# A change to a kernel

A Trainium2 kernel in raw Bass. Each change is traced through the code before it is run; then its result is given, and at the end why.

## The inputs

From the reference program:

~~~python
kernel_name = 'mk_decoder_postln_d1_seqx_r8_1b9ce9'
~~~

The reference program's inputs, by name, type and shape:

~~~text
x: float32 [32, 64, 512]
ctx_4096: float32 [32, 64, 512]
mask_BxSxS2_ff1: float32 [32, 64, 64]
L0_attn_Wq: float32 [512, 512]
L0_attn_bq: float32 [512]
L0_attn_Wk: float32 [512, 512]
L0_attn_bk: float32 [512]
L0_attn_Wv: float32 [512, 512]
L0_attn_bv: float32 [512]
L0_attn_Wo: float32 [512, 512]
L0_attn_bo: float32 [512]
L0_xattn_wq: float32 [512, 4096]
L0_xattn_wk: float32 [512, 1024]
L0_xattn_wv: float32 [512, 1024]
L0_xattn_wo: float32 [4096, 512]
L0_ffn_gate_w: float32 [16, 512]
L0_ffn_bias: float32 [16]
L0_ffn_Wg: float32 [16, 256, 512]
L0_ffn_Wu: float32 [16, 256, 512]
L0_ffn_Wd: float32 [16, 512, 256]
L0_ffn_Sg: float32 [256, 512]
L0_ffn_Su: float32 [256, 512]
L0_ffn_Sd: float32 [512, 256]
~~~

## The kernel

This version passes the check below. Parts that the changes do not touch are left out, as marked.

~~~python
import concourse.bass as bass
from concourse import mybir
from contextlib import ExitStack
F32, F16, U32 = mybir.dt.float32, mybir.dt.float16, mybir.dt.uint32
ALU, ACT, AX = mybir.AluOpType, mybir.ActivationFunctionType, mybir.AxisListType
B, S, D = 32, 64, 512
T = B * S
P = 128
NT = T // P
TQ = 4
NQ = NT // TQ
QT = TQ * P
# ... lines 13 to 17 left out
NE, TOPK, FI = 16, 4, 256
IB = FI // P
ST = 256
SH = ST // P
PICKS = T * TOPK
NTILES = -(-((PICKS + NE * (ST - 1)) // ST) // 2) * 2
COLS = (NTILES + 2) * SH
DUMMY = 4 * SH
# ... lines 26 to 30 left out
class Timeline:
    def __init__(self, sem, body, rounds, post=(), steps=NQ):
        self.sem, self.body, self.rounds, self.post, self.steps = sem, list(body), rounds, list(post), steps
# ... lines 34 to 37 left out
    def start(self, eng):
        eng.sem_inc(self.sem, len(self.body))
    def mark(self, instruction, name, step):
        order = self.post if step.i is None else self.body
        key = name if step.i is None else (step.q, name)
        assert order[self.cursor] == key, (order[self.cursor], key)
        self.cursor = (self.cursor + 1) % len(order)
        instruction.then_inc(self.sem, 1)
    def value(self, name, step, back=0):
        n = len(self.body)
        if step.i is None:
            if back == 0:
                return (self.rounds + 1) * n + self.post_index[name] + 1
            return self.rounds * n + self.index[(self.steps - back, name)] + 1
        q = step.q - back
        if q >= 0:
            return step.i * n + n + self.index[(q, name)] + 1
        return step.i * n + self.index[(q + self.steps, name)] + 1
class Step:
    def __init__(self, i, q):
        self.i, self.q = i, q
def events(per_step, extra=(), steps=NQ):
    out = []
    for q in range(steps):
        for name in per_step:
            out.append((q, name))
            for qq, after, names in extra:
                if qq == q and after == name:
                    out += [(q, x) for x in names]
# ... lines 67 to 73 stand in the diff
            return where.enter_context(nc.sbuf_tensor(name, shape, dt))
        def sem(name):
            return top.enter_context(nc.semaphore(name))
        bank = [top.enter_context(nc.psum_tensor(f"bank{n}", [P, 512], F32)) for n in range(8)]
        acc = sb("acc", [P, NT, D])
# ... lines 79 to 83 left out
        eps = sb("eps", [P, 1])
# ... lines 85 to 92 left out
        def met(eng):
            eng.sem_inc(s_met, 1)
        def split_on_pool(pool, chain, raw, hi, lo, scale=None):
# ... lines 96 to 106 left out
        def layernorm(tag, last, prefetch=None, prepare=None):
            with ExitStack() as ctx:
# ... lines 109 to 111 left out
                s_out = [sem(f"{tag}_s_out{j}") for j in range(TQ)] if last else None
                order = [f"norm{j}" for j in range(TQ)] + ([] if last else [f"lo{j}" for j in range(TQ)])
                DV = Timeline(sem(f"{tag}_dve"), [(0, n) for n in order], NQ)
                AC = Timeline(sem(f"{tag}_act"), [(0, f"{w}{j}") for j in range(TQ) for w in ("hi", "back")], NQ)
                PE = Timeline(sem(f"{tag}_pe"), [(0, f"turn{j}") for j in range(TQ)], NQ)
# ... lines 117 to 145 left out
                def _(act):
                    act.wait_ge(s_ag, NT)
                    act.activation(rstd[:, :, :], mv[:, :, 1:2], ACT.Sqrt, bias=eps[:, :]).then_inc(s_sq, 1)
                    if last:
                        return
                    AC.start(act)
                    with act.Fori(0, NQ) as i:
                        r = Step(i, 0)
                        for j in range(TQ):
                            act.wait_ge(PE.sem, PE.value(f"turn{j}", r))
                            AC.mark(act.activation(xh[:, :, bass.ds(i * QT + j * P, P)],
                                                   bank[j][:, :].rearrange("p (k t) -> p k t", k=KD), ACT.Copy), f"hi{j}", r)
                            AC.mark(act.activation(acc[:, i * TQ + j, :], xn[j][:, :], ACT.Copy), f"back{j}", r)
                @block.gpsimd
                def _(pool):
                    if prepare:
                        prepare(pool)
                @block.sync
                def _(sp):
                    if prefetch:
                        prefetch(sp)
                    if last:
                        for j in range(TQ):
                            sp.sem_inc(s_out[j], 16)
                        with sp.Fori(0, NQ) as i:
                            r = Step(i, 0)
                            for j in range(TQ):
                                sp.wait_ge(DV.sem, DV.value(f"norm{j}", r))
                                met(sp)
                                sp.dma_start(out[bass.ds(i * QT + j * P, P), :], xn[j][:, :]).then_inc(s_out[j], 16)
                        for j in range(TQ):
                            sp.wait_ge(s_out[j], 16 * (NQ + 1))
                @block.tensor
                def _(pe):
                    if last:
                        return
                    PE.start(pe)
                    with pe.Fori(0, NQ) as i:
                        r = Step(i, 0)
                        for j in range(TQ):
                            pe.wait_ge(DV.sem, DV.value(f"norm{j}", r))
                            pe.wait_ge(DV.sem, before(DV, f"lo{j}", r))
                            for k in range(KD):
                                mm = pe.transpose(bank[j][:, k * P:(k + 1) * P], xn[j][:, k * P:(k + 1) * P], ident[:, :])
                            PE.mark(mm, f"turn{j}", r)
# ... lines 191 to 197 left out
        def self_attention(prefetch_ctx):
            NG, FW = H1 // HG, 3 * P
            with ExitStack() as ctx:
                def b(name, shape, dt=F32):
                    return sb("sa_" + name, shape, dt, ctx)
# ... lines 203 to 219 left out
                SB, PTB, PVB = [bank[2], bank[3]], [bank[4], bank[5]], bank[6]
# ... lines 221 to 292 left out
                    def load(n):
                        src = views[n // NQ][0].rearrange("(k p) t -> p k t", p=P)
                        q = n % NQ
                        pool.dma_start(stage[n % 2][:, :, :], src[:, :, q * QT:(q + 1) * QT]).then_inc(s_stage[n % 2], 16)
# ... lines 297 to 463 left out
                                dve.wait_ge(AC.sem, AC.value("wfh", st))
# ... lines 465 to 474 left out
                            dve.wait_ge(DV.sem, DV.value("sum", st))
# ... lines 476 to 509 left out
                        pe.wait_ge(DV.sem, DV.value("no", st, 1))
# ... lines 511 to 522 left out
                        pe.wait_ge(DV.sem, DV.value("no", st))
# ... lines 524 to 577 left out
        def cross_attention():
            NG = HKV
            FW = GQ * HD2 + 2 * HD2
            with ExitStack() as ctx:
                def b(name, shape, dt=F32):
                    return sb("xa_" + name, shape, dt, ctx)
# ... lines 584 to 587 left out
                NR = 1 + GQ
# ... lines 589 to 599 left out
                SB, PTB, PVB = [bank[2], bank[3]], [bank[4], bank[5]], [bank[6], bank[7]]
# ... lines 601 to 815 left out
                                dve.wait_ge(AC.sem, AC.value("wfh", st))
# ... lines 817 to 827 left out
                            dve.wait_ge(DV.sem, DV.value("sum", st))
# ... lines 829 to 834 left out
                def _(pe):
# ... lines 836 to 868 left out
                    def scores(st, h):
                        pe.wait_ge(DV.sem, DV.value(f"mn{h}", st, 1))
                        pe.wait_ge(DV.sem, DV.value(f"l{NR - 1}", st))
                        for bb in range(2 * TQ):
                            pair = "p a s -> p (a s)"
                            mm = three_pass(pe, SB[h][:, 64 * bb:64 * bb + 64],
# ... lines 875 to 877 left out
                    with pe.Fori(0, NG) as i:
                        for q in range(NQ):
# ... lines 880 to 892 left out
                            for t in range(TQ):
                                tk = slice(q * QT + t * P, q * QT + (t + 1) * P)
                                mm = three_pass(pe, o[:, t * P:(t + 1) * P],
# ... lines 896 to 907 left out
        def shared_weights(m):
            s_w, s_c, s_ch = sem("se_w"), sem("se_c"), sem("se_chain")
            def prefetch(sp):
                sp.dma_start(blocks(raw_front, KD)(2 * FI), egu[NE * D:, :].rearrange("(k p) n -> p k n", p=P)).then_inc(s_w, 16)
                sp.dma_start(blocks(raw_out, IB)(D), ed[NE * FI:, :].rearrange("(k p) n -> p k n", p=P)).then_inc(s_w, 16)
# ... lines 913 to 922 stand in the diff
                for raw, hi, lo, n in ((raw_front, front_h, front_l, KD * 2 * FI), (raw_out, out_h, out_l, IB * D)):
                    split_on_pool(pool, chain, raw[:, 0:n], hi[:, 0:n], lo[:, 0:n], WS)
            return prefetch, prepare
        class MoeBuffers:
            pass
        def moe_buffers(where):
            def b(name, shape, dt=F32):
                return sb("moe_" + name, shape, dt, where)
# ... lines 931 to 937 left out
            m.rows = [b(f"rows{p}", [P, SH, 2 * D], F16) for p in range(2)]
            m.xth = [b(f"xth{p}", [P, KD, ST], F16) for p in range(2)]
            m.xtl = [b(f"xtl{p}", [P, KD, ST], F16) for p in range(2)]
# ... lines 941 to 947 stand in the diff
            m.w4 = b("w4", [P, NT, TOPK])
            return m
        def expert_weights(sp, m, tile, par, s_rf, s_ro, front=True, outer=True):
            e = sp.value_load(m.owner[0:1, bass.ds(tile, 1)], min_val=0, max_val=NE - 1)
            if front:
                sp.dma_start(m.raw_f[par].rearrange("p (k n) -> p k n", k=KD),
                             egu[bass.ds(e * D, D), :].rearrange("(k p) n -> p k n", p=P)).then_inc(s_rf, 16)
            if outer:
                sp.dma_start(m.raw_o[par].rearrange("p (k n) -> p k n", k=IB),
                             ed[bass.ds(e * FI, FI), :].rearrange("(k p) n -> p k n", p=P)).then_inc(s_ro, 16)
        def gather_rows(pool, m, columns, par, s_rows):
            for h in range(SH):
                pool.indirect_dma_start(m.rows[par][:, h, :], None, xs[:, :],
                                        bass.IndirectOffsetOnAxis(columns[h], 0)).then_inc(s_rows, 16)
        def turn_rows(pe, m, par):
            for part in range(2):
                for h in range(SH):
                    for k in range(KD):
                        c = (k % 2) * ST + h * P
                        mm = pe.matmul(bank[4 + 2 * part + k // 2][:, c:c + P],
# ... lines 968 to 970 left out
        def turned(m, par, part, half):
            dst = (m.xth, m.xtl)[part][par][:, 2 * half:2 * half + 2, :]
            return dst, bank[4 + 2 * part + half][:, :].rearrange("p (k t) -> p k t", k=2)
        def route_and_shared(m):
            with ExitStack() as ctx:
                def b(name, shape, dt=F32):
                    return sb("ro_" + name, shape, dt, ctx)
                gh, gl = b("gh", [P, KD, NE], F16), b("gl", [P, KD, NE], F16)
                raw, bi, io, lim, bel = m.gate, m.bias, m.count, m.limits, m.below
# ... lines 980 to 984 left out
                chosen = b("chosen", [P, NT, NE], F16)
                before = b("before", [P, NT + 1, NE])
                more, till, start, end = b("more", [P, NE, T // ST]), b("till", [P, NE]), b("start", [P, NE]), b("end", [P, NE])
                prior, past, own = b("prior", [P, NE, NE]), b("past", [1, NTILES + 2, NE]), b("own", [1, NTILES + 2])
                slotf, col, row = b("slotf", [P, TOPK, NT]), b("col", [P, TOPK, NT]), b("row", [P, TOPK, NT])
# ... lines 990 to 996 stand in the diff
                zh, zl = b("zh", [P, IB, QT], F16), b("zl", [P, IB, QT], F16)
                wf_h, wf_l = (blocks(w, KD)(2 * FI) for w in (front_h, front_l))
                wo_h, wo_l = (blocks(w, IB)(D) for w in (out_h, out_l))
                s_g, s_v, s_x, s_rows, s_w = (sem("ro_" + n) for n in ("g", "v", "x", "rows", "w"))
                N0 = Step(None, 0)
                def quad(name, q, n):
                    return [f"{name}{q}.{k}" for k in range(n)]
                def place(*n):
# ... lines 1005 to 1022 stand in the diff
                @block.sync
                def _(sp):
                    for q in range(NQ):
                        rows = xs[q * QT:(q + 1) * QT, :].rearrange("(t p) n -> p t n", p=P)
                        wait(sp, AC, f"th{q}")
                        sp.dma_start(rows[:, :, 0:D], th[:, :, :]).then_inc(s_x, 16)
                        wait(sp, PO, f"tl{q}")
# ... lines 1030 to 1040 stand in the diff
                    chain(pool.tensor_copy(m.identh[:, :], ident[:, :]))
                    def low_tokens(q):
                        wait(pool, AC, f"th{q}")
# ... lines 1044 to 1073 stand in the diff
                    low_parts(3)
                    pool.wait_ge(s_rows, 16 * SH)
                @block.scalar
                def _(act):
                    def high_tokens(q):
                        if q:
# ... lines 1080 to 1087 stand in the diff
                            AC.mark(act.activation(sgl[:, n, :], bank[2 + 2 * n][:, :], ACT.Silu, scale=1 / WS), f"si{q}.{n}", N0)
                            wait(act, DV, f"z{q}.{n}")
                            if q:
                                wait(act, PE, f"y{q - 1}.3")
                            AC.mark(act.activation(zh[:, n, :], z[:, n, :], ACT.Copy), f"zh{q}.{n}", N0)
                    high_tokens(0)
                    wait(act, PE, "logits")
                    AC.mark(act.activation(sg[:, :, :].rearrange("p t e -> p (t e)"), bank[0][:, 0:NT * NE], ACT.Exp,
# ... lines 1096 to 1105 stand in the diff
                    wait(act, PE, "turn")
                    for half in range(2):
                        dst, src = turned(m, 0, 0, half)
                        AC.mark(act.activation(dst, src, ACT.Copy), f"xh{half}", N0)
                @block.vector
                def _(dve):
# ... lines 1112 to 1116 left out
                    def product(q, n):
                        wait(dve, AC, f"si{q}.{n}")
                        if q:
                            wait(dve, PO, f"zl{q - 1}.{n}")
                        DV.mark(dve.scalar_tensor_tensor(z[:, n, :], bank[3 + 2 * n][:, :], OS / WS, sgl[:, n, :],
                                                         ALU.mult, ALU.mult), f"z{q}.{n}", N0)
# ... lines 1123 to 1141 stand in the diff
                            DV.mark(dve.scalar_tensor_tensor(acc[:, q * TQ + t, :], bank[6 + t % 2][:, :], 1 / (WS * OS),
                                                             acc[:, q * TQ + t, :], ALU.mult, ALU.add), f"y{q}.{t}", N0)
                    tall = [P, NT, NE]
                    dve.tensor_scalar(gh[:, :, :], raw[:, :, :], WS, None, ALU.mult).then_inc(s_g, 1)
# ... lines 1146 to 1148 left out
                    wait(dve, AC, "sig")
# ... lines 1150 to 1169 left out
                    DV.mark(dve.tensor_tensor(chosen[:, :, :], where[:, 0, :, :], where[:, 1, :, :], ALU.add), "chosen", N0)
# ... lines 1171 to 1174 left out
                    wait(dve, PE, "counts")
# ... lines 1176 to 1199 left out
                    def floor_of_quotient(out, x, d):
                        then(dve.tensor_scalar(out, x, 1 / d, -(d - 1) / (2 * d), ALU.mult, ALU.add))
                        then(dve.tensor_scalar(out, out, ROUND, None, ALU.add))
                        then(dve.tensor_scalar(out, out, ROUND, None, ALU.subtract))
                    floor_of_quotient(col[:, :, :], slotf[:, :, :], P)
                    DV.mark(dve.scalar_tensor_tensor(row[:, :, :].rearrange("p j t -> p (j t)"), col[:, :, :].rearrange("p j t -> p (j t)"),
# ... lines 1206 to 1224 stand in the diff
                    floor_of_quotient(turn_no[:, :], filled[:, :], T)
                    dve.tensor_tensor(empty[:, :], empty[:, :], m.spare[:, DUMMY:], ALU.mult)
                    dve.tensor_copy(m.to[:, 0:DUMMY], m.spare[:, 0:DUMMY])
                    then(dve.scalar_tensor_tensor(turn_no[:, :], turn_no[:, :], -float(T), filled[:, :], ALU.mult, ALU.add))
                    dve.tensor_tensor(m.to[:, DUMMY:], empty[:, :], filled[:, :], ALU.add)
                    DV.mark(dve.tensor_copy(m.list[:, :], turn_no[:, :]), "list", N0)
                    add(2)
                    wait(dve, AC, "wfh")
# ... lines 1233 to 1236 left out
                    for half in range(2):
                        dst, src = turned(m, 0, 1, half)
                        DV.mark(dve.tensor_copy(dst, src), f"xl{half}", N0)
                    add(3)
                @block.tensor
# ... lines 1242 to 1253 stand in the diff
                        for n in blocks_of:
                            if q:
                                wait(pe, DV, f"z{q - 1}.{n}")
                            for u in range(2):
                                c = u * FI + n * P
                                mm = three_pass(pe, bank[2 + 2 * n + u][:, :],
                                                [(wf_h[:, k, c:c + P], wf_l[:, k, c:c + P], xh[:, k, tok], xl[:, k, tok])
                                                 for k in range(KD)])
                            PE.mark(mm, f"gu{q}.{n}", N0)
                    def back(q):
                        wait(pe, PO, f"zl{q}.1")
# ... lines 1265 to 1274 left out
                    wait(pe, DV, "split")
                    for t in range(NT):
                        tok = slice(t * P, (t + 1) * P)
                        mm = three_pass(pe, bank[0][:, t * NE:(t + 1) * NE],
                                        [(xh[:, k, tok], xl[:, k, tok], gh[:, k, :], gl[:, k, :]) for k in range(KD)])
                    PE.mark(mm, "logits", N0)
                    front(0)
                    wait(pe, DV, "chosen")
# ... lines 1283 to 1290 stand in the diff
                    front(2, [0])
                    place_picks(4, 5)
                    front(2, [1])
# ... lines 1294 to 1296 left out
                    pe.wait_ge(s_rows, 16 * SH)
                    wait(pe, DV, "z3.1")
# ... lines 1299 to 1301 left out
        def experts(m):
            NR, U = NTILES // 2, 2
            with ExitStack() as ctx:
                def b(name, shape, dt=F32):
                    return sb("mo_" + name, shape, dt, ctx)
                sg, z = b("sg", [P, IB, ST]), b("z", [P, IB, ST])
                zh = [b(f"zh{j}", [P, IB, ST], F16) for j in range(2)]
                zl = [b(f"zl{j}", [P, IB, ST], F16) for j in range(2)]
# ... lines 1310 to 1312 left out
                s_rf, s_ro, s_rows, s_yo = ([sem(f"mo_{n}{j}") for j in range(2)] for n in ("rf", "ro", "rows", "yo"))
                PE = Timeline(sem("mo_pe"), events(["gu0", "gu1", "turn", "y0", "y1"], steps=U), NR, ["y0", "y1"], U)
                AC = Timeline(sem("mo_act"), events(["woh", "si0", "wfh", "si1", "xh0", "xh1", "y0"], steps=U), NR, ["y0"], U)
                DV = Timeline(sem("mo_dve"), events(["z0", "wol", "wfl", "z1", "xl0", "xl1", "y1"], steps=U), NR, ["y1"], U)
                PO = Timeline(sem("mo_pool"), events(["to", "cols", "zh0", "zl0", "zh1", "zl1"], steps=U), NR, ["to0", "to1"], U)
                wf = [[w.rearrange("p (k n) -> p k n", k=KD) for w in (m.wf_h[p], m.wf_l[p])] for p in range(2)]
                wo = [[w.rearrange("p (k n) -> p k n", k=IB) for w in (m.wo_h[p], m.wo_l[p])] for p in range(2)]
# ... lines 1320 to 1328 stand in the diff
                            sp.wait_ge(DV.sem, DV.value("wfl", st, 1))
                            met(sp)
                            expert_weights(sp, m, tile, q, s_rf[q], None, outer=False)
# ... lines 1332 to 1334 left out
                    for j in range(2):
                        sp.wait_ge(s_rf[j], 16 * (NR + 1))
                        sp.wait_ge(s_ro[j], 16 * (NR + 1))
                @block.gpsimd
                def _(pool):
                    s_zero = sem("mo_zero")
                    pool.memset(zh[1][:], 0.0)
                    pool.memset(zl[1][:], 0.0).then_inc(s_zero, 1)
# ... lines 1343 to 1349 left out
                    def store(st, par, first, evacuated):
                        pool.wait_ge(s_yo[par], (st.i if st.i is not None else NR) * (16 * SH) + 16 * SH)
                        met(pool)
                        name = "to" if st.i is not None else f"to{par}"
                        PO.mark(pool.tensor_copy(rows_to[par][:, :], m.to[:, bass.ds(first, SH)]), name, st)
                        pool.wait_ge(PO.sem, PO.value(name, st))
                        pool.wait_ge(AC.sem, AC.value("y0", st, evacuated))
                        pool.wait_ge(DV.sem, DV.value("y1", st, evacuated))
                        met(pool)
                        scatter(par, rows_to[par])
# ... lines 1360 to 1363 left out
                    with pool.Fori(0, NR) as i:
                        for q in range(U):
# ... lines 1366 to 1370 left out
                            pool.wait_ge(PO.sem, PO.value("cols", st))
# ... lines 1372 to 1415 left out
                def _(dve):
# ... lines 1417 to 1421 left out
                    with dve.Fori(0, NR) as i:
                        for q in range(U):
# ... lines 1424 to 1432 left out
                            dve.wait_ge(AC.sem, AC.value("wfh", st))
# ... lines 1434 to 1436 left out
                            for half in range(2):
                                dst, src = turned(m, nx, 1, half)
# ... lines 1439 to 1442 left out
                def _(pe):
                    PE.start(pe)
                    def back_out(st):
                        par = (st.q + 1) % 2
                        pe.wait_ge(PO.sem, PO.value("zl1", st, 1))
# ... lines 1448 to 1456 left out
                    with pe.Fori(0, NR) as i:
                        for q in range(U):
                            st, nx = Step(i, q), (q + 1) % 2
                            pe.wait_ge(DV.sem, DV.value("xl1", st, 1))
                            pe.wait_ge(AC.sem, AC.value("xh1", st, 1))
                            for n in range(IB):
                                pe.wait_ge(DV.sem, DV.value(f"z{n}", st, 1))
                                for u in range(2):
                                    c = u * FI + n * P
                                    mm = three_pass(pe, bank[n][:, u * ST:(u + 1) * ST],
# ... lines 1467 to 1469 left out
                            pe.wait_ge(s_rows[nx], i * (16 * SH) + 16 * SH)
# ... lines 1471 to 1473 left out
        def combine_and_normalise(m):
            with ExitStack() as ctx:
                rows = [sb(f"co_rows{q}", [P, TOPK, D], F32, ctx) for q in range(TQ)]
# ... lines 1477 to 1556 stand in the diff
                for dst, src in loads:
                    sp.dma_start(dst, src).then_inc(s_w, 16)
            def prepare(pool):
# ... lines 1560 to 1562 left out
                pool.wait_ge(s_w, 16 * len(loads))
# ... lines 1564 to 1585 left out
        with ExitStack() as held:
            shared = moe_buffers(held)
# ... lines 1588 to 1591 left out
def kernel(**inputs):
# ... lines 1593 to 1598 left out
    inv = (np.float32(1.0) / np.power(np.float32(10000.0), np.arange(0, HD2, 2, dtype=np.float32) / np.float32(HD2))).astype(np.float32)
# ... lines 1600 to 1602 left out
    arrays = {
# ... lines 1604 to 1617 left out
        "causal": np.where(np.arange(S)[None, :] <= pos[:, None], np.float32(BIG), np.float32(-1e30)).astype(np.float32),
        "cosT": np.concatenate([cos, cos]).astype(np.float32),
        "sinT": np.concatenate([-sin, sin]).astype(np.float32),
# ... lines 1621 to 1627 stand in the diff
        "ones": np.ones((P, P), np.float16),
        "lower": np.triu(np.ones((P, P), np.float16), 1),
    }
# ... lines 1631 to 1642 left out
~~~

## The check

Each version is built for the chip and then run in the instruction-level simulator with its race detector on. The run must end, and the outputs must be finite and agree with the reference within bounds. A version can fail by a data race, a semaphore race, a deadlock, NaN or inf, wrong values, a read of memory that it has not written, or a refusal by the build. The simulator fills memory that was never written with NaN and refuses most reads of bytes that still belong to an earlier tile.

## Change 1, to the kernel above

~~~diff
--- before.py
+++ after.py
@@ -67,7 +67,7 @@
     return out
 def build(nc, x, xT, cT, maskf, wqT, bq, wkT, bk, wvT, bv, woT, bo, xwq, xwk, xwv, xwo,
           gwT, gbias, egu, ed, causal, cosT, sinT, parity, eye,
-          iota, pickno, spare, limits, below, ones, lower, xs, ys, out):
+          iota, tileno, partno, spare, limits, below, ones, lower, xs, ys, out):
     top = ExitStack()
     with top:
         def sb(name, shape, dt=F32, where=top):
@@ -913,10 +913,10 @@
                 sp.dma_start(m.gate[:, :, :], gwT.rearrange("(k p) n -> p k n", p=P)).then_inc(s_c, 16)
                 sp.dma_start(m.bias[:, :], gbias.rearrange("(a n) -> a n", a=1).to_broadcast([P, NE])).then_inc(s_c, 16)
                 sp.dma_start(m.below[:, :, :], below).then_inc(s_c, 16)
-                for dst, src in ((m.count, iota), (m.pick_no, pickno), (m.limits, limits), (m.spare, spare), (m.ones, ones),
+                for dst, src in ((m.count, iota), (m.tile_no, tileno), (m.part_no, partno), (m.limits, limits), (m.spare, spare), (m.ones, ones),
                                  (m.lower, lower)):
                     sp.dma_start(dst[:, :], src).then_inc(s_c, 16)
-                sp.wait_ge(s_c, 16 * 9)
+                sp.wait_ge(s_c, 16 * 10)
             def prepare(pool):
                 chain = chained(pool, s_ch)
                 pool.wait_ge(s_w, 32)
@@ -941,7 +941,8 @@
             m.identh = b("identh", [P, P], F16)
             m.list = b("list", [P, COLS], U32)
             m.gate, m.bias, m.count = b("gate", [P, KD, NE]), b("bias", [P, NE]), b("count", [P, P])
-            m.pick_no, m.limits, m.spare = b("pick_no", [P, TOPK * NT]), b("limits", [P, T // ST]), b("spare", [P, COLS + DUMMY])
+            m.limits, m.spare = b("limits", [P, T // ST]), b("spare", [P, COLS + DUMMY])
+            m.tile_no, m.part_no = b("tile_no", [P, TOPK * NT]), b("part_no", [P, 1])
             m.below, m.ones, m.lower = b("below", [P, NE, NE]), b("ones", [P, P], F16), b("lower", [P, P], F16)
             m.owner = b("owner", [1, NTILES + 2], U32)
             m.to = b("to", [P, COLS + DUMMY], U32)
@@ -990,7 +991,8 @@
                 filled, empty, turn_no = b("filled", [P, COLS]), b("empty", [P, COLS]), b("turn_no", [P, COLS])
                 NR = 8
                 PLACES = TOPK * NT // NR
-                at_row, at_col = ([b(f"{w}{n}", [P, NR, c]) for n in range(2)] for w, c in (("at_row", P), ("at_col", COLS)))
+                at_row, at_col, part_at, tile_at = ([b(f"{w}{n}", [P, NR, c], F16) for n in range(2)] for w, c in
+                                                    (("at_row", P), ("at_col", COLS), ("part_at", COLS), ("tile_at", COLS)))
                 th = m.rows[1][:, :, :].rearrange("p h n -> p (h n)").rearrange("p (t n) -> p t n", t=TQ)
                 tl = b("tl", [P, TQ, D], F16)
                 sgl, z = raw_front[:, 2048:3072].rearrange("p (n t) -> p n t", n=IB), b("z", [P, IB, QT])
@@ -1005,18 +1007,21 @@
                     return [f"place{k}" for k in n]
                 assert PLACES == 8
                 PE = Timeline(sem("ro_pe"), [], 0,
-                              ["logits"] + quad("gu", 0, IB) + ["counts"] + quad("y", 0, TQ) + quad("gu", 1, IB) + place(0, 1)
+                              ["logits"] + quad("gu", 0, IB) + ["counts"] + quad("gu", 1, IB) + quad("y", 0, TQ) + place(0, 1)
                               + quad("y", 1, TQ) + place(2, 3) + ["gu2.0"] + place(4, 5) + ["gu2.1"] + place(6, 7)
                               + quad("y", 2, TQ) + quad("gu", 3, IB) + ["turn"] + quad("y", 3, TQ))
                 shared_act = [[f"{w}{q}.{n}" for n in range(IB) for w in ("si", "zh")] for q in range(NQ)]
-                AC = Timeline(sem("ro_act"), [], 0, ["th0", "sig"] + shared_act[0] + ["th1", "th2"] + shared_act[1] + ["th3"]
-                              + shared_act[2] + ["wfh"] + shared_act[3] + ["xh0", "xh1"])
+                AC = Timeline(sem("ro_act"), [], 0, ["th0", "sig"] + shared_act[0] + ["th1"] + shared_act[1] + ["part0", "part1", "th2"]
+                              + ["part2", "part3", "th3"] + shared_act[2][:2] + ["part4", "part5"] + shared_act[2][2:]
+                              + ["part6", "part7", "wfh"] + shared_act[3] + ["xh0", "xh1"])
                 DV = Timeline(sem("ro_dve"), [], 0,
-                              ["split"] + quad("z", 0, IB) + ["chosen", "slots"] + quad("y", 0, TQ) + quad("z", 1, IB) + ["row0", "row1"]
-                              + quad("y", 1, TQ) + ["row2", "row3", "z2.0", "row4", "row5", "z2.1", "row6", "row7", "list"]
+                              ["split"] + quad("z", 0, IB) + ["chosen", "slots"] + quad("z", 1, IB) + quad("y", 0, TQ)
+                              + ["col0", "row0", "col1", "row1"] + quad("y", 1, TQ)
+                              + ["col2", "row2", "col3", "row3", "z2.0", "col4", "row4", "col5", "row5", "z2.1",
+                                 "col6", "row6", "col7", "row7", "list"]
                               + quad("y", 2, TQ) + ["wfl"] + quad("z", 3, IB) + ["xl0", "xl1"] + quad("y", 3, TQ))
-                PO = Timeline(sem("ro_pool"), [], 0, ["tl0"] + quad("zl", 0, IB) + ["tl1", "tl2"] + quad("zl", 1, IB) + ["col0", "tl3"]
-                              + [f"col{g}" for g in range(2, PLACES, 2)] + quad("zl", 2, IB) + quad("zl", 3, IB))
+                PO = Timeline(sem("ro_pool"), [], 0, ["tl0"] + quad("zl", 0, IB) + ["tl1"] + quad("zl", 1, IB) + ["tile0", "tile1", "tl2"]
+                              + ["tile2", "tile3", "tl3", "tile4", "tile5", "zl2.0", "tile6", "tile7", "zl2.1"] + quad("zl", 3, IB))
                 block = ctx.enter_context(nc.Block())
                 def wait(eng, tl_, name):
                     eng.wait_ge(tl_.sem, tl_.value(name, N0))
@@ -1030,11 +1035,7 @@
                         sp.dma_start(rows[:, :, D:2 * D], tl[:, :, :]).then_inc(s_x, 16)
                     wait(sp, DV, "slots")
                     expert_weights(sp, m, 0, 0, s_w, s_w)
-                    wait(sp, PE, "gu3.1")
-                    wait(sp, DV, "z3.1")
-                    wait(sp, PE, "y3.3")
-                    expert_weights(sp, m, 1, 1, s_w, s_w)
-                    sp.wait_ge(s_w, 64)
+                    sp.wait_ge(s_w, 32)
                 @block.gpsimd
                 def _(pool):
                     chain = chained(pool, sem("ro_pool_chain"))
@@ -1044,30 +1045,31 @@
                         if q:
                             pool.wait_ge(s_x, 32 * q)
                         PO.mark(pool.tensor_tensor(tl[:, :, :], acc[:, q * TQ:(q + 1) * TQ, :], th, ALU.subtract), f"tl{q}", N0)
+                    def low_part(q, n):
+                        wait(pool, AC, f"zh{q}.{n}")
+                        if q:
+                            wait(pool, PE, f"y{q - 1}.3")
+                        PO.mark(pool.tensor_tensor(zl[:, n, :], z[:, n, :], zh[:, n, :], ALU.subtract), f"zl{q}.{n}", N0)
                     def low_parts(q):
                         for n in range(IB):
-                            wait(pool, AC, f"zh{q}.{n}")
-                            if q:
-                                wait(pool, PE, f"y{q - 1}.3")
-                            PO.mark(pool.tensor_tensor(zl[:, n, :], z[:, n, :], zh[:, n, :], ALU.subtract), f"zl{q}.{n}", N0)
-                    def columns(g):
-                        if g >= 2:
-                            wait(pool, PE, f"place{g - 2}")
-                        for n in range(NR):
-                            j, t = (g * NR + n) // NT, (g * NR + n) % NT
-                            i = pool.tensor_scalar(at_col[g % 2][:, n, :], io[:, 0:COLS], col[:, j, t:t + 1], None, ALU.is_equal)
-                        PO.mark(i, f"col{g}", N0)
+                            low_part(q, n)
+                    def tile_numbers(*groups):
+                        for g in groups:
+                            wait(pool, DV, f"col{g}")
+                            no = m.tile_no[:, g * NR:(g + 1) * NR].rearrange("p (n a) -> p n a", a=1).to_broadcast([P, NR, COLS])
+                            PO.mark(pool.tensor_tensor(tile_at[g % 2][:, :, :], at_col[g % 2][:, :, :], no, ALU.mult), f"tile{g}", N0)
                     low_tokens(0)
                     low_parts(0)
                     low_tokens(1)
+                    low_parts(1)
+                    tile_numbers(0, 1)
                     low_tokens(2)
-                    low_parts(1)
-                    wait(pool, DV, "slots")
-                    columns(0)
+                    tile_numbers(2, 3)
                     low_tokens(3)
-                    for g in range(2, PLACES, 2):
-                        columns(g)
-                    low_parts(2)
+                    tile_numbers(4, 5)
+                    low_part(2, 0)
+                    tile_numbers(6, 7)
+                    low_part(2, 1)
                     pool.wait_ge(s_x, 32 * NQ)
                     wait(pool, DV, "list")
                     gather_rows(pool, m, [m.list[:, h:h + 1] for h in range(SH)], 0, s_rows)
@@ -1080,8 +1082,13 @@
                             act.wait_ge(s_x, 32 * q)
                             wait(act, PO, f"tl{q - 1}")
                         AC.mark(act.activation(th, acc[:, q * TQ:(q + 1) * TQ, :], ACT.Copy), f"th{q}", N0)
-                    def shared(q):
-                        for n in range(IB):
+                    def part_numbers(*groups):
+                        for g in groups:
+                            wait(act, DV, f"col{g}")
+                            AC.mark(act.activation(part_at[g % 2][:, :, :], at_col[g % 2][:, :, :], ACT.Copy,
+                                                   scale=m.part_no[:, 0:1]), f"part{g}", N0)
+                    def shared(q, blocks_of=range(IB)):
+                        for n in blocks_of:
                             wait(act, PE, f"gu{q}.{n}")
                             if q:
                                 wait(act, DV, f"z{q - 1}.{n}")
@@ -1096,10 +1103,15 @@
                                            scale=-1 / WS), "sig", N0)
                     shared(0)
                     high_tokens(1)
+                    shared(1)
+                    part_numbers(0, 1)
                     high_tokens(2)
-                    shared(1)
+                    part_numbers(2, 3)
                     high_tokens(3)
-                    shared(2)
+                    shared(2, [0])
+                    part_numbers(4, 5)
+                    shared(2, [1])
+                    part_numbers(6, 7)
                     act.wait_ge(s_w, 32)
                     AC.mark(act.activation(m.wf_h[0], m.raw_f[0], ACT.Copy, scale=WS), "wfh", N0)
                     shared(3)
@@ -1123,19 +1135,17 @@
                     def products(q):
                         for n in range(IB):
                             product(q, n)
-                    def rows_of(g):
-                        if g >= 2:
-                            wait(dve, PE, f"place{g - 2}")
-                        if g % 2:
-                            shape = [P, NR, COLS]
-                            c = col[:, :, :].rearrange("p j t -> p (j t)")[:, g * NR:(g + 1) * NR]
-                            dve.tensor_tensor(at_col[1][:, :, :], io[:, 0:COLS].rearrange("p (a c) -> p a c", a=1).to_broadcast(shape),
-                                              c.rearrange("p (n a) -> p n a", a=1).to_broadcast(shape), ALU.is_equal)
-                        for n in range(NR):
-                            j, t = (g * NR + n) // NT, (g * NR + n) % NT
-                            i = dve.tensor_scalar(at_row[g % 2][:, n, :], io[:, :], row[:, j, t:t + 1], m.pick_no[:, g * NR + n:g * NR + n + 1],
-                                                  ALU.is_equal, ALU.mult)
-                        DV.mark(i, f"row{g}", N0)
+                    def one_hot(out, values, g):
+                        shape = [P, NR, out.shape[2]]
+                        v = values[:, :, :].rearrange("p j t -> p (j t)")[:, g * NR:(g + 1) * NR]
+                        return dve.tensor_tensor(out[:, :, :], io[:, 0:shape[2]].rearrange("p (a c) -> p a c", a=1).to_broadcast(shape),
+                                                 v.rearrange("p (n a) -> p n a", a=1).to_broadcast(shape), ALU.is_equal)
+                    def locate(*groups):
+                        for g in groups:
+                            if g >= 2:
+                                wait(dve, PE, f"place{g - 2}")
+                            DV.mark(one_hot(at_col[g % 2], col, g), f"col{g}", N0)
+                            DV.mark(one_hot(at_row[g % 2], row, g), f"row{g}", N0)
                     def add(q):
                         for t in range(TQ):
                             wait(dve, PE, f"y{q}.{t}")
@@ -1206,19 +1216,15 @@
                                                      -float(P), slotf[:, :, :].rearrange("p j t -> p (j t)"),
                                                      ALU.mult, ALU.add), "slots", N0)
                     wait(dve, DV, "slots")
+                    products(1)
                     add(0)
-                    products(1)
-                    rows_of(0)
-                    rows_of(1)
+                    locate(0, 1)
                     add(1)
-                    rows_of(2)
-                    rows_of(3)
+                    locate(2, 3)
                     product(2, 0)
-                    rows_of(4)
-                    rows_of(5)
+                    locate(4, 5)
                     product(2, 1)
-                    rows_of(6)
-                    rows_of(7)
+                    locate(6, 7)
                     wait(dve, PE, f"place{PLACES - 1}")
                     then(dve.tensor_scalar(filled[:, :], bank[0][:, 0:COLS], -1.0, 0.0, ALU.add, ALU.max))
                     then(dve.tensor_scalar(empty[:, :], bank[0][:, 0:COLS], 0.0, None, ALU.is_equal))
@@ -1242,12 +1248,14 @@
                 def _(pe):
                     def place_picks(*groups):
                         for g in groups:
-                            if g % 2 == 0:
-                                wait(pe, PO, f"col{g}")
+                            wait(pe, PO, f"tile{g}")
+                            wait(pe, AC, f"part{g}")
                             wait(pe, DV, f"row{g}")
                             for n in range(NR):
-                                mm = pe.matmul(bank[0][:, 0:COLS], at_row[g % 2][:, n, :], at_col[g % 2][:, n, :],
-                                               start=g == 0 and n == 0, stop=g == PLACES - 1 and n == NR - 1)
+                                pe.matmul(bank[0][:, 0:COLS], at_row[g % 2][:, n, :], tile_at[g % 2][:, n, :],
+                                          start=g == 0 and n == 0, stop=False)
+                                mm = pe.matmul(bank[0][:, 0:COLS], at_row[g % 2][:, n, :], part_at[g % 2][:, n, :],
+                                               start=False, stop=g == PLACES - 1 and n == NR - 1)
                             PE.mark(mm, f"place{g}", N0)
                     def front(q, blocks_of=range(IB)):
                         tok = slice(q * QT, (q + 1) * QT)
@@ -1283,8 +1291,8 @@
                     taken = chosen[:, :, :].rearrange("p t e -> p (t e)")
                     pe.matmul(bank[1][:, 0:256], m.lower[:, :], taken, start=True, stop=True)
                     PE.mark(pe.matmul(bank[1][:, 256:512], m.ones[:, :], taken, start=True, stop=True), "counts", N0)
+                    front(1)
                     back(0)
-                    front(1)
                     place_picks(0, 1)
                     back(1)
                     place_picks(2, 3)
@@ -1320,9 +1328,9 @@
                 block = ctx.enter_context(nc.Block())
                 @block.sync
                 def _(sp):
-                    for s in (s_rf, s_ro):
-                        for j in range(2):
-                            sp.sem_inc(s[j], 16)
+                    for s in (s_rf[0], s_ro[0]):
+                        sp.sem_inc(s, 16)
+                    expert_weights(sp, m, 1, 1, s_rf[1], s_ro[1])
                     with sp.Fori(0, NR) as i:
                         for q in range(U):
                             st, tile = Step(i, q), i * U + q + 2
@@ -1477,80 +1485,109 @@
                 st_ = [sb(f"co_st{q}", [P, 6], F32, ctx) for q in range(TQ)]
                 mv_ = [sb(f"co_mv{q}", [P, 2], F32, ctx) for q in range(TQ)]
                 rs_ = [sb(f"co_rs{q}", [P, 1], F32, ctx) for q in range(TQ)]
-                w = [sb(f"co_w{q}", [P, TOPK], F32, ctx) for q in range(TQ)]
+                part = [[sb(f"co_part{h}_{q}", [P, D], F32, ctx) for q in range(2)] for h in range(2)]
                 res = [sb(f"co_res{q}", [P, D], F32, ctx) for q in range(TQ)]
                 s_rows, s_out = [sem(f"co_rows{q}") for q in range(TQ)], [sem(f"co_out{q}") for q in range(TQ)]
-                extra = [(q, "agg", ["inv", "norm"]) for q in range(1, TQ)] + [(TQ - 1, "agg", ["inv_last", "norm_last"])]
-                DV = Timeline(sem("co_dve"), events(["w", "add0", "add1", "add2", "add3", "stats", "agg"], extra), NQ)
-                AC = Timeline(sem("co_act"), events(["sqrt"]), NQ)
+                DV = Timeline(sem("co_dve"), events(["add0", "inv", "add1", "norm", "add2", "stats", "agg"]), NQ, ["inv", "norm"])
+                AC = Timeline(sem("co_act"), events(["part0", "part1", "sqrt"]), NQ, ["sqrt"])
+                PO = Timeline(sem("co_pool"), events(["sum"]), NQ)
                 block = ctx.enter_context(nc.Block())
                 def normed(st):
                     return ("norm", Step(st.i, st.q + 1)) if st.q < TQ - 1 else ("norm_last", st)
                 @block.sync
                 def _(sp):
-                    def load(st, tile):
-                        sp.dma_start(rows[st.q][:, :, :], ys[0:PICKS, :].rearrange("(j t) d -> t j d", j=TOPK)[bass.ds(tile * P, P), :, :]
-                                     ).then_inc(s_rows[st.q], 16)
+                    def load(q, tile):
+                        sp.dma_start(rows[q][:, :, :], ys[0:PICKS, :].rearrange("(j t) d -> t j d", j=TOPK)[bass.ds(tile * P, P), :, :]
+                                     ).then_inc(s_rows[q], 16)
+                    def store(st, tile):
+                        q = (st.q - 1) % TQ if st.i is not None else TQ - 1
+                        sp.wait_ge(DV.sem, DV.value("norm", st))
+                        met(sp)
+                        sp.dma_start(out[bass.ds(tile * P, P), :], res[q][:, :]).then_inc(s_out[q], 16)
                     for q in range(TQ):
-                        load(Step(0, q), q)
+                        load(q, q)
                         sp.sem_inc(s_out[q], 16)
                     with sp.Fori(0, NQ) as i:
                         for q in range(TQ):
                             st = Step(i, q)
-                            sp.wait_ge(DV.sem, DV.value("add3", st))
+                            sp.wait_ge(DV.sem, DV.value("add1", st))
                             met(sp)
-                            load(st, (i * TQ + q + TQ) % NT)
-                            name, at = normed(Step(i, q - 1)) if q else (None, None)
-                            if q:
-                                sp.wait_ge(DV.sem, DV.value(name, at))
-                                met(sp)
-                                sp.dma_start(out[bass.ds(i * QT + (q - 1) * P, P), :], res[q - 1][:, :]).then_inc(s_out[q - 1], 16)
-                        sp.wait_ge(DV.sem, DV.value("norm_last", Step(i, TQ - 1)))
-                        met(sp)
-                        sp.dma_start(out[bass.ds(i * QT + (TQ - 1) * P, P), :], res[TQ - 1][:, :]).then_inc(s_out[TQ - 1], 16)
+                            sp.wait_ge(AC.sem, AC.value("part1", st))
+                            met(sp)
+                            load(q, (i * TQ + q + TQ) % NT)
+                            store(st, (i * TQ + q + NT - 1) % NT)
+                    store(Step(None, 0), NT - 1)
                     for q in range(TQ):
                         sp.wait_ge(s_rows[q], 16 * (NQ + 1))
-                        sp.wait_ge(s_out[q], 16 * (NQ + 1))
+                        sp.wait_ge(s_out[q], 16 * (NQ + 1 + (q == TQ - 1)))
+                @block.gpsimd
+                def _(pool):
+                    PO.start(pool)
+                    with pool.Fori(0, NQ) as i:
+                        for q in range(TQ):
+                            st = Step(i, q)
+                            pool.wait_ge(AC.sem, AC.value("part1", st))
+                            PO.mark(pool.tensor_tensor(part[0][q % 2][:, :], part[0][q % 2][:, :], part[1][q % 2][:, :], ALU.add), "sum", st)
                 @block.scalar
                 def _(act):
+                    def root(st):
+                        q = (st.q - 1) % TQ if st.i is not None else TQ - 1
+                        act.wait_ge(DV.sem, DV.value("agg", st, 1))
+                        AC.mark(act.activation(rs_[q][:, :], mv_[q][:, 1:2], ACT.Sqrt, bias=eps[:, :]), "sqrt", st)
                     AC.start(act)
                     with act.Fori(0, NQ) as i:
                         for q in range(TQ):
                             st = Step(i, q)
-                            act.wait_ge(DV.sem, DV.value("agg", st))
-                            AC.mark(act.activation(rs_[q][:, :], mv_[q][:, 1:2], ACT.Sqrt, bias=eps[:, :]), "sqrt", st)
+                            act.wait_ge(s_rows[q], i * 16 + 16)
+                            act.wait_ge(DV.sem, DV.value("add2", st, 2))
+                            act.wait_ge(PO.sem, PO.value("sum", st, 2))
+                            for h in range(2):
+                                AC.mark(act.activation(part[h][q % 2][:, :], rows[q][:, 2 + h, :], ACT.Copy,
+                                                       scale=m.w4[:, i * TQ + q, 2 + h:3 + h]), f"part{h}", st)
+                            root(st)
+                    root(Step(None, 0))
                 @block.vector
                 def _(dve):
+                    s_one = sem("co_one")
+                    dve.memset(rs_[TQ - 1][:, :], 1.0)
+                    dve.memset(mv_[TQ - 1][:, :], 1.0).then_inc(s_one, 1)
+                    dve.wait_ge(s_one, 1)
                     DV.start(dve)
+                    def own(name, st, back=0):
+                        dve.wait_ge(DV.sem, DV.value(name, st, back))
+                    def inverse(st):
+                        q = (st.q - 1) % TQ if st.i is not None else TQ - 1
+                        dve.wait_ge(AC.sem, AC.value("sqrt", st))
+                        DV.mark(dve.reciprocal(rs_[q][:, :], rs_[q][:, :]), "inv", st)
+                    def norm(st, tile, i):
+                        q = (st.q - 1) % TQ if st.i is not None else TQ - 1
+                        own("inv", st)
+                        dve.wait_ge(s_out[q], i * 16 + 16 if st.i is not None else 16 * (NQ + 1))
+                        DV.mark(dve.tensor_scalar(res[q][:, :], acc[:, tile, :], mv_[q][:, 0:1], rs_[q][:, 0:1],
+                                                  ALU.subtract, ALU.mult), "norm", st)
                     with dve.Fori(0, NQ) as i:
-                        def own(name, st):
-                            dve.wait_ge(DV.sem, DV.value(name, st))
-                        def finish(st, q, a, b_):
-                            dve.wait_ge(AC.sem, AC.value("sqrt", Step(i, q)))
-                            DV.mark(dve.reciprocal(rs_[q][:, :], rs_[q][:, :]), a, st)
-                            own(a, st)
-                            dve.wait_ge(s_out[q], i * 16 + 16)
-                            DV.mark(dve.tensor_scalar(res[q][:, :], acc[:, i * TQ + q, :], mv_[q][:, 0:1], rs_[q][:, 0:1],
-                                                      ALU.subtract, ALU.mult), b_, st)
                         for q in range(TQ):
-                            st, tile = Step(i, q), acc[:, i * TQ + q, :]
-                            DV.mark(dve.tensor_copy(w[q][:, :], m.w4[:, i * TQ + q, :]), "w", st)
-                            own("w", st)
+                            st, tile = Step(i, q), i * TQ + q
+                            def add(j):
+                                DV.mark(dve.scalar_tensor_tensor(acc[:, tile, :], rows[q][:, j, :], m.w4[:, tile, j:j + 1], acc[:, tile, :],
+                                                                 ALU.mult, ALU.add), f"add{j}", st)
                             dve.wait_ge(s_rows[q], i * 16 + 16)
-                            for j in range(TOPK):
-                                if j:
-                                    own(f"add{j - 1}", st)
-                                DV.mark(dve.scalar_tensor_tensor(tile, rows[q][:, j, :], w[q][:, j:j + 1], tile,
-                                                                 ALU.mult, ALU.add), f"add{j}", st)
-                            own("add3", st)
+                            add(0)
+                            inverse(st)
+                            own("add0", st)
+                            add(1)
+                            norm(st, (i * TQ + q + NT - 1) % NT, i)
+                            own("add1", st)
+                            dve.wait_ge(PO.sem, PO.value("sum", st))
+                            DV.mark(dve.tensor_tensor(acc[:, tile, :], acc[:, tile, :], part[0][q % 2][:, :], ALU.add), "add2", st)
+                            own("add2", st)
                             met(dve)
-                            DV.mark(dve.bn_stats(st_[q][:, :], tile), "stats", st)
+                            DV.mark(dve.bn_stats(st_[q][:, :], acc[:, tile, :]), "stats", st)
                             own("stats", st)
                             met(dve)
                             DV.mark(dve.bn_aggr(mv_[q][:, :], st_[q][:, :]), "agg", st)
-                            if q:
-                                finish(st, q - 1, "inv", "norm")
-                        finish(Step(i, TQ - 1), TQ - 1, "inv_last", "norm_last")
+                    inverse(Step(None, 0))
+                    norm(Step(None, 0), NT - 1, None)
         def first_group(tag, loads, front):
             s_w, s_c = sem(f"{tag}_w0"), sem(f"{tag}_w0_chain")
             def prefetch(sp):
@@ -1621,7 +1658,8 @@
         "parity": np.stack([(np.arange(P) // HD1) % 2 == e for e in range(2)], axis=1).astype(np.float32),
         "eye": np.eye(P, dtype=np.float32),
         "iota": np.broadcast_to(np.arange(P, dtype=np.float32), (P, P)),
-        "pickno": (1 + np.arange(P)[:, None] + P * np.arange(TOPK * NT)[None, :]).astype(np.float32),
+        "tileno": np.broadcast_to(P * np.arange(TOPK * NT, dtype=np.float32), (P, TOPK * NT)),
+        "partno": 1 + np.arange(P, dtype=np.float32)[:, None],
         "spare": (PICKS + np.arange(P)[:, None] + P * np.arange(COLS + DUMMY)[None, :]).astype(np.float32),
         "limits": np.broadcast_to(np.arange(T // ST, dtype=np.float32) * ST, (P, T // ST)),
         "below": np.broadcast_to(np.tril(np.ones((NE, NE), np.float32), -1), (P, NE, NE)),
~~~

### Trace

1. Hunks in order.
- Build arguments: `pickno` becomes `tileno`, `partno`.
- `shared_weights`: one more constant load, final wait 16*9 to 16*10.
- `moe_buffers`: `tile_no` [128, 64], `part_no` [128, 1] replace `pick_no`.
- `route_and_shared` buffers: `at_row`, `at_col` become F16; new `part_at`, `tile_at`, two each, [128, 8, COLS] F16.
- Timelines `ro_pe`, `ro_act`, `ro_dve`, `ro_pool` reordered; `part*`, `tile*`, `col*` added.
- sync: the second expert load leaves, `s_w` wait 64 to 32.
- gpsimd: `low_part`, `tile_numbers`; new order.
- scalar: `part_numbers`, `shared(q, blocks_of)`; `shared(1)` now precedes `high_tokens(2)`.
- vector: `one_hot`, `locate`; `products(1)` now precedes `add(0)`.
- tensor: two matmuls per `n` of each place into bank 0; `front(1)` now precedes `back(0)`.
- `experts`: sync issues tile 1's load on `s_rf[1]`, `s_ro[1]`.
- `combine_and_normalise`: Pool and ACT take half of the sum, normalisation is delayed one step.
- Host arrays `tileno`, `partno`.

2. Constants. Three earlier `s_c` loads plus the loop's seven (`iota, tileno, partno, limits, spare, ones, lower`) are 10, and the wait is 16*10. Before, 3 + 6 = 9. `tile_no` and `part_no` are both loaded there under those names, and the host shapes [128, 64] and [128, 1] match. The count closes.

3. Can F16 hold the numbers? `tileno` gives 128*k for k up to 63, at most 8064: six significant bits times a power of two, exact. `partno` is 1 to 128, exact. One-hot values are 0 or 1. Row times tile plus row times part adds in fp32 to 1 + p + 128*k, which is the old `pickno`. `start` is true only on g=0, n=0's first matmul, and every later one has start=False on the same columns of bank 0, so the accumulation group is intact.

4. Do Pool and ACT read `at_col` safely, and are buffers reused in order? `tile_numbers` and `part_numbers` wait on DV `col{g}`. For g >= 2, `locate` waits on `place{g-2}`, and PE reached that only after `tile{g-2}` and `part{g-2}`, so the readers of `at_col[g%2]` are done. Writing `tile_at[g%2]` follows `col{g}`, hence `place{g-2}`. `place_picks` also waits on `row{g}`. The waits cover all five buffers. All these operands are SBUF, so Pool never touches PSUM.

5. Marks against order lists. PE code: gu0, counts, `front(1)`, `back(0)`, place 0-1, `back(1)`, place 2-3, gu2.0, place 4-5, gu2.1, place 6-7; the list agrees. ACT: th0, sig, shared 0, th1, shared 1, part0-1, th2, part2-3, th3, si/zh2.0, part4-5, si/zh2.1, part6-7, wfh; agrees (`shared_act[2][:2]` is si2.0, zh2.0). DV: z0, chosen, slots, z1, y0, col/row 0-1, y1 and so on; agrees. No assertion fires in the printed code.

6. The reorder around quarter 1 moves four engines at once, so each queue is run by hand.
DV after "slots": `products(1)`, which is product(1,0), product(1,1); then `add(0)`, which marks y0.0 to y0.3.
ACT after th1: `shared(1)`. For n=0: wait PE gu1.0, wait DV z0.0, write si1.0, `wait(act, DV, f"z{q}.{n}")` = z1.0, then `if q: wait(act, PE, f"y{q - 1}.3")` = y0.3, write zh1.0. Only then does n=1 start with si1.1.
PE after counts: `front(1)` gives gu1.0 and gu1.1 (needing z0.0, z0.1, done), then `back(0)` gives y0.0 to y0.3.

7. Can DV get through `products(1)`? product(1,0) waits on si1.0, which needs gu1.0: granted. It also waits on PO zl0.0: granted. z1.0 is marked. product(1,1) opens with `wait(dve, AC, "si1.1")`. ACT is still before zh1.0, held by PE y0.3. So z1.1, and with it all of `add(0)`, depends on PE finishing `back(0)`.

8. Can PE finish `back(0)` without DV's `add(0)`? `back` starts with `wait(pe, PO, "zl0.1")`, which Pool marked in `low_parts(0)`: granted. Its body is left out, but DV reads the outputs as `bank[6 + t % 2][:, :]`, whole 512-column banks: y0.0 in bank 6, y0.1 in bank 7, y0.2 in bank 6 again, y0.3 in bank 7 again. y0.2 would overwrite y0.0 before DV's y0.0 add has read it unless PE is held for it. In the version that passes under the race detector, nothing but `back` lies between y0.0 and y0.2 on PE, so the hold on DV y0.0 must be inside `back`; the diff shows no change there.

9. The cycle then closes. DV waits for si1.1 before it can reach y0.0; si1.1 sits behind zh1.0 on ACT; zh1.0 waits for PE y0.3; y0.3 sits behind y0.2 on PE; y0.2 waits for DV y0.0. The Trainium skill's PSUM page says ScalarE and VectorE queues are strict FIFO, and matmuls run in program order, so no engine can pass its wait. The values do not help: timeline semaphores count marks in list order, and y0.0 comes after z1.1 in `ro_dve`.

10. Was the cycle absent before? `add(0)` came before `products(1)` on DV, so y0.0 to y0.3 were drained without needing si1.1, PE reached y0.3, and ACT then released zh1.0. For q=2 the new code has `add(1)` before `product(2, 0)`, so y1.3 is reachable before zh2.0. For q=3 the timeline has y2 before z3. Only quarter 1 is inverted.

11. Does Pool rescue anything? Its `low_parts(1)` waits on zh1.0 and y0.3, so it joins the stall, and sync waits behind th2. No printed instruction elsewhere increments `ro_act` or `ro_dve`.

12. Remaining places, briefly. Sync's removed waits on gu3.1, z3.1, y3.3 go with the removed load, which now stands in `experts`; its `s_rf[1]`, `s_ro[1]` increments of 16 replace the `sem_inc` credits. In combine, `mv_[3]` and `rs_[3]` are set to 1.0 before the first delayed inverse and norm, ordered by `s_one` and `DV.start`. The provisional store to tile 15 at i=0 is followed by a norm that waits on `s_out[3]` before the true one, and the final wait counts 16*(NQ+2) for that buffer. The SP reload waits on both add1 and part1, covering both readers of `rows`. No fault stands out.

13. Weighing: the place arithmetic and combine hold up on the printed lines. The quarter-1 cycle between DV, ACT and PE is met on every schedule, in the routing block before any combine. If `back` had no hold on y0.0 the bank reuse would be a race instead, but that would also have failed the passing version. The forecast is a deadlock.

Verdict before the run: it deadlocks (chance of passing: 4 in 100).

### Result

The version deadlocked.

~~~text
DeadlockException: Deadlock detected!
simulate(): machine quiescent with 30 timeline(s) still parked — deadlock:
  core 0 I-6170: parked on SemWait { wait: SyncWait { sync_type: semaphore, id: 155, ant_name: Some("ro_act"), wait_mode: sem_ge_imm, wait_value: Some(14), wait_reg: None }, receive_overhead_ns: 0 }
  core 0 I-6216: parked on SemWait { wait: SyncWait { sync_type: semaphore, id: 155, ant_name: Some("ro_act"), wait_mode: sem_ge_imm, wait_value: Some(9), wait_reg: None }, receive_overhead_ns: 8 }
  core 0 I-6285: parked on SemWait { wait: SyncWait { sync_type: semaphore, id: 154, ant_name: Some("ro_pe"), wait_mode: sem_ge_imm, wait_value: Some(10), wait_reg: None }, receive_overhead_ns: 8 }
  core 0 I-6480: parked on SemWait { wait: SyncWait { sync_type: semaphore, id: 155, ant_name: Some("ro_act"), wait_mode: sem_ge_imm, wait_value: Some(10), wait_reg: None }, receive_overhead_ns: 11 }
  core 0 I-6880: parked on SemWait { wait: SyncWait { sync_type: semaphore, id: 156, ant_name: Some("ro_dve"), wait_mode: sem_ge_imm, wait_value: Some(8), wait_reg: None }, receive_overhead_ns: 29 }
[cut]
~~~

## Trying a fix

Steps 6 to 9 found it: in the printed part of the cut message, `ro_act` 10 is DV awaiting si1.1, `ro_pe` 10 is ACT awaiting y0.3, and `ro_dve` 8 is PE awaiting y0.0. The repair must let `add(0)` run before `product(1, 1)`.

~~~diff
--- before.py
+++ after.py
@@ -1016,5 +1016,5 @@
                               + ["part6", "part7", "wfh"] + shared_act[3] + ["xh0", "xh1"])
                 DV = Timeline(sem("ro_dve"), [], 0,
-                              ["split"] + quad("z", 0, IB) + ["chosen", "slots"] + quad("z", 1, IB) + quad("y", 0, TQ)
+                              ["split"] + quad("z", 0, IB) + ["chosen", "slots", "z1.0"] + quad("y", 0, TQ) + ["z1.1"]
                               + ["col0", "row0", "col1", "row1"] + quad("y", 1, TQ)
                               + ["col2", "row2", "col3", "row3", "z2.0", "col4", "row4", "col5", "row5", "z2.1",
@@ -1217,6 +1217,7 @@
                                                      ALU.mult, ALU.add), "slots", N0)
                     wait(dve, DV, "slots")
-                    products(1)
+                    product(1, 0)
                     add(0)
+                    product(1, 1)
                     locate(0, 1)
                     add(1)
~~~

DV can drain y0.0 to y0.3 after z1.0, so PE reaches y0.3, ACT writes zh1.0 and then si1.1, and `product(1, 1)` is released. The DV list follows the new order with the same number of marks, and no buffer or bank changes. Quarters 2 and 3 already add the preceding quarter first. The main risk is a second fault in the new place or combine code, which the deadlock kept from running. Chance of passing: 85 in 100.

The patched version passed the check.

The pass confirms that letting `add(0)` run before `product(1, 1)` breaks the ring; the patched version was not run on a chip. The patch cures the fault and keeps `front(1)` before `back(0)`, giving up only z1.1 before quarter 0's adds. "The repair must let `add(0)` run before `product(1, 1)`" is too strong: writing si1.1 before zh1.0 on ACT, with its list reordered, would also open the ring.

## Why change 1 failed

The deciding rule, from code and message: on in-order engines, no wait may need a mark queued behind itself, whether directly or through other engines' queues. The passing kernel had `add(0)` first, draining banks 6 and 7 without si1.1. A chip (not run) would likely hang too: the waits are real semaphore waits, and the Trainium skill's PSUM page gives ScalarE and VectorE strict FIFO queues and program-ordered matmuls.

The trace in hindsight. Steps 6 to 9 decided it, and step 11's Pool and sync stalls are the other two waits in the printed part of the message, `ro_act` 9 (zh1.0) and 14 (th2).

Step 4 is false in "all five buffers": the code has four pairs, `at_row`, `at_col`, `part_at`, `tile_at`, so eight tiles; its ordering argument still holds.

Step 8 rested on the left-out body of `back`, inferred from `bank[6 + t % 2]`. The parked wait for `ro_dve` 8 settles that doubt, and with it step 13's alternative of a race. Step 5 left the Pool list unchecked; the printed calls do follow it. Step 12's finding of no fault in the remaining places agrees with the pass of the patched version.

To carry over. When a reorder changes which marks stand behind a wait on an in-order engine, follow that wait through the other engines' queues until every branch ends at a mark already made, or one needs a mark queued behind the wait itself, which is a deadlock.
